# A change to a kernel

A Trainium2 kernel in Tile. Each change is traced through the code before it is run; then its result is given, and at the end why.

## The inputs

From the reference program:

~~~python
kernel_name = 'mk_prb_d1_jaxref_r4_92c536'
~~~

The reference program's inputs, by name, type and shape:

~~~text
L0_attn_x: float32 [4, 1024, 256]
L0_attn_W_qkv: float32 [256, 768]
L0_attn_b_qkv: float32 [768]
L0_attn_W_out: float32 [256, 256]
L0_attn_b_out: float32 [256]
L0_ffn_w_gate: float32 [16, 256]
L0_ffn_w1_e: float32 [16, 128, 256]
L0_ffn_w3_e: float32 [16, 128, 256]
L0_ffn_w2_e: float32 [16, 256, 128]
L0_ffn_w1_s: float32 [256, 256]
L0_ffn_w3_s: float32 [256, 256]
L0_ffn_w2_s: float32 [256, 256]
~~~

## The kernel

This version passes the check below. Parts that the changes do not touch are left out, as marked.

~~~python
from contextlib import ExitStack
import concourse.bass as bass
import concourse.tile as tile
from concourse import mybir
from concourse.masks import make_identity
from concourse._compat import with_exitstack
F32 = mybir.dt.float32
I32 = mybir.dt.int32
AF = mybir.ActivationFunctionType
ALU = mybir.AluOpType
AX = mybir.AxisListType
PSUM = bass.MemoryType.PSUM
P = 128
B, T, C = 4, 1024, 256
H, DH = 16, 16
NC_ = C // P
TT = T // P
NT = B * TT
NG = H // 4
E, F = 16, 128
FS = 256
G, EG = 4, 4
TOPK_G, TOPK = 2, 4
VS = DH + 1
VW = H * VS + 16
HALF = 512
QT = 4
SL = 256
R = SL // P
PAIRS = (NT * P * TOPK // P + E - 1 + R - 1) // R
TILES = PAIRS * R
SLOTS = TILES * P
WE = 2 * NC_ * F + C
STEPS = B * NG * 2 * TT
PROJECT = 29
ROUTE_FROM = 9
PUT_FROM = 33
TILES_FROM = 98
SHARED = ((10, 36),)
GET_AHEAD = 3
FILL_FROM, FILLS = 9, 8
FFN_AHEAD = 3
@with_exitstack
def kernel_body(
    ctx: ExitStack,
    tc: tile.TileContext,
    x: bass.AP,
    w_qkv: bass.AP,
    b_qkv: bass.AP,
    w_out: bass.AP,
    b_out: bass.AP,
    w_gate: bass.AP,
    w1: bass.AP,
    w3: bass.AP,
    w2: bass.AP,
    w1s: bass.AP,
    w3s: bass.AP,
    w2s: bass.AP,
    cos: bass.AP,
    sin: bass.AP,
    out: bass.AP,
):
    nc = tc.nc
    xf = x.rearrange("b t c -> (b t) c")
    outf = out.rearrange("b t c -> (b t) c")
    keep = ctx.enter_context(tc.tile_pool(name="keep", bufs=1))
    dram = ctx.enter_context(tc.tile_pool(name="dram", bufs=1, space=bass.MemoryType.DRAM))
    banks = ctx.enter_context(tc.tile_pool(name="banks", bufs=8, space=PSUM))
    k = Kit(tc, banks)
    k.ident = keep.tile([P, P], F32, name="ident")
    make_identity(nc, k.ident)
    power = keep.tile([P, QT], F32, name="power")
    nc.gpsimd.memset(power, -0.5)
    k.slot_i = keep.tile([P, NT, TOPK], I32, name="slot_i")
    k.wk = keep.tile([P, NT, TOPK], F32, name="wk")
    k.tile_e = keep.tile([P, TILES], I32, name="tile_e")
    wqkv_sb = keep.tile([P, NC_, 3 * C + E], F32, name="wqkv_sb")
    bqk_sb = keep.tile([P, 2 * C], F32, name="bqk_sb")
    bv_sb = keep.tile([P, NC_], F32, name="bv_sb")
    wout_sb = keep.tile([P, NC_, C], F32, name="wout_sb")
    cos_sb = keep.tile([P, TT, DH], F32, name="cos_sb")
    sin_sb = keep.tile([P, TT, DH], F32, name="sin_sb")
    k.bo_sb = keep.tile([P, C], F32, name="bo_sb")
    k.w1s_sb = keep.tile([P, NC_, FS], F32, name="w1s_sb")
    k.w3s_sb = keep.tile([P, NC_, FS], F32, name="w3s_sb")
    k.w2s_sb = keep.tile([P, FS // P, C], F32, name="w2s_sb")
    k.xnd = dram.tile([NT * P, C], F32, name="xnd")
    k.xnTd = dram.tile([B, P, NC_, T], F32, name="xnTd")
    k.xs = dram.tile([SLOTS, C], F32, name="xs")
    k.ys = dram.tile([SLOTS, C], F32, name="ys")
    k.we = dram.tile([E * P, WE], F32, name="we")
    k.acc = dram.tile([NT * P, C], F32, name="acc")
    k.xf, k.outf = xf, outf
    att = Attention(ctx, k, wqkv_sb, bqk_sb, bv_sb, wout_sb, cos_sb, sin_sb)
    k.xnTp = ctx.enter_context(tc.tile_pool(name="xnTp", bufs=2))
    xnT = {}
    rt = tc.tile_pool(name="rt", bufs=1, side="right")
    rt_pool = rt.__enter__()
    logits = rt_pool.tile([P, NT, E], F32, name="logits", tag="logits")
    ff = ctx.enter_context(tc.tile_pool(name="ff", bufs=2))
    norm = Norm(k, att, ff, keep, logits, power)
    att.logits = logits
    wg_sb = wqkv_sb[:, :, 3 * C :]
    nc.scalar.dma_start(out=wg_sb, in_=w_gate.rearrange("(c p) e -> p c e", p=P))
    wg8 = keep.tile([P, NC_, P // E, E], F32, name="wg8")
    nc.scalar.copy(wg8, wg_sb.unsqueeze(2).to_broadcast([P, NC_, P // E, E]))
    norm.wg8 = wg8.rearrange("p c r e -> p c (r e)")
    nc.scalar.dma_start(out=k.bo_sb, in_=b_out.partition_broadcast(P))
    nc.scalar.dma_start(out=bv_sb, in_=b_qkv[2 * C :].rearrange("(c p) -> p c", p=P))
    norm.load(0)
    norm.load(1)
    k.sp(wqkv_sb[:, :, : 3 * C], w_qkv.rearrange("(c p) f -> p c f", p=P))
    k.sp(bqk_sb, b_qkv[: 2 * C].partition_broadcast(P))
    k.sp(cos_sb, cos.rearrange("(t p) d -> p t d", p=P))
    k.sp(sin_sb, sin.rearrange("(t p) d -> p t d", p=P))
    for q in range(2, NT // QT):
        norm.load(q)
    att.xnT = xnT = norm.xnT
    norm.first(0)
    norm.first(1)
    norm.turn(0, 0)
    norm.turn(0, 1)
    stats, powers = norm.stats_later()
    for t in range(TT + 2):
        if t in (2, 3):
            norm.turn(1, t - 2)
        if t == 3:
            norm.store(0)
            norm.store(1)
        if t < TT:
            att.product(0, t)
        if t >= 6:
            att.max_round(0, 0, 2 * (t - 6))
        if t >= 2:
            att.turn_unit(0, t - 2)
            for _ in range(7):
                if stats:
                    stats.pop(0)()
        if t < TT:
            att.rotate(0, t)
    assert not stats
    with tc.issue_after(k.rotary):
        for power_of in powers:
            power_of()
    norm.scale(2)
    for qt in range(4):
        att.max_round(0, 0, 2 * qt + 1)
    att.max_off(0, 0, 0)
    def weights():
        nc.scalar.dma_start(out=k.w1s_sb, in_=w1s.rearrange("(c p) f -> p c f", p=P))
        nc.scalar.dma_start(out=k.w3s_sb, in_=w3s.rearrange("(c p) f -> p c f", p=P))
        nc.scalar.dma_start(out=k.w2s_sb, in_=w2s.rearrange("(c p) h -> p c h", p=P))
        k.sp(wout_sb, w_out.rearrange("(c p) f -> p c f", p=P))
    def fill(n):
        if n == 0:
            k.zero = ff.tile([P, QT, C], F32, name="zero", tag="st")
            nc.gpsimd.memset(k.zero, 0.0)
        i0, i1 = n * PAIRS // FILLS, (n + 1) * PAIRS // FILLS
        ins = nc.scalar.dma_start(
            out=k.xs[i0 * SL : i1 * SL, :].rearrange("(i p r) c -> p i (r c)", p=P, r=R),
            in_=k.zero[:, :R, :].rearrange("p r c -> p (r c)").unsqueeze(1).to_broadcast(
                [P, i1 - i0, R * C]
            ),
        )
        tc.keep_in_program_order(ins)
    k.at_step = {1: weights}
    for n in range(FILLS):
        k.at_step[FILL_FROM + 2 * n] = lambda n=n: fill(n)
    of_e = k.we.rearrange("(e p) f -> p e f", p=P)
    def line_up(n):
        if n < 2 * NC_:
            i, c = divmod(n, NC_)
            w = (w1, w3)[i][c * P : (c + 1) * P, :].rearrange("p (e f) -> p e f", f=F)
            to = of_e[:, :, n * F : (n + 1) * F]
        else:
            w = w2.rearrange("p (e f) -> p e f", f=C)
            to = of_e[:, :, 2 * NC_ * F :]
        nc.scalar.dma_start(out=to, in_=w)
    for n in range(5):
        k.at_step[FILL_FROM + 2 * FILLS + 3 * n] = lambda n=n: line_up(n)
    beside = Beside(k, xnT, ff)
    routing_tensor = []
    routing = route(k, rt_pool, logits, routing_tensor)
    shared = beside.shared_units()
    n_put = NT * TOPK
    done = {"shared": 0}
    tiles, ex = None, None
    def pieces(step):
        nonlocal tiles
        now = norm.pieces(step, att.own(step))
        while routing_tensor:
            now.append(routing_tensor.pop(0))
        due = 0
        if SHARED[0][0] <= step:
            due = min(SHARED[0][1], 1 + (step - SHARED[0][0]) * 3 // 7)
        if tiles is not None and not tiles:
            due = min(len(shared), SHARED[0][1] + (step - TILES_FROM - PAIRS) * 2 // 5)
        while done["shared"] < due:
            now.append(shared[done["shared"]])
            done["shared"] += 1
        if step == TILES_FROM:
            tiles = beside.expert_units(ex.enter_context(ex_pool()))
        if tiles:
            now.append(tiles.pop(0))
            if not tiles:
                done["tiles"] = step
        return now
    def ex_pool():
        return tc.tile_pool(name="ex", bufs=2, side="right")
    def advance():
        nonlocal routing
        if routing is not None and next(routing, "end") == "end":
            routing = None
            rt.__exit__(None, None, None)
    ex = ExitStack()
    now = pieces(0)
    for step in range(STEPS):
        beside.tick()
        norm.moves(step)
        if step in k.at_step:
            with tc.issue_after(k.last_exp):
                k.at_step[step]()
        bits = []
        if routing is not None and step >= ROUTE_FROM:
            bits += [advance] * (1 if step >= PUT_FROM else 2 if k.ranking else 3)
        if step >= PUT_FROM and beside.put_next < n_put:
            assert k.slots_known
            bits[:0] = [beside.put] * 2
        if step > done.get("tiles", STEPS):
            if beside.got == 0:
                ex.close()
                beside.rows = att.rows = ctx.enter_context(
                    tc.tile_pool(name="gp", bufs=4, side="right")
                )
            for _ in range(2 if step < STEPS - 2 * TT else 1):
                bits += [beside.get, beside.add]
        then = pieces(step + 1) if step + 1 < STEPS else []
        att.step(now, bool(then), bits)
        now = then
    beside.flush()
    att.last_steps()
class Kit:
    def __init__(self, tc, banks):
        self.tc, self.nc, self.banks = tc, tc.nc, banks
        self.last_sp = self.last_exp = None
        self.ranking = self.slots_known = False
        self.summed = 0
    def pe(self, ins):
        self.tc.keep_in_program_order(ins)
    def bank(self, shape, name):
        return self.banks.tile(shape, F32, name=name, tag="b")
    def sp(self, out, in_):
        ins = self.nc.sync.dma_start(out=out, in_=in_)
        self.tc.keep_in_program_order(ins)
        self.last_sp = ins.ins
    def paced(self, ins):
        self.tc.add_manual_dep(
            ins,
            self.pace.name,
            mybir.DependencyInfo(mybir.DependencyClass.Sync, mybir.DependencyReason.DATA),
            reason="pace",
        )
    def rows(self, dram, t, n):
        return dram[t * P : (t + n) * P, :].rearrange("(t p) c -> p t c", p=P)
class Norm:
    def __init__(self, k, att, ff, keep, logits, power):
        self.k, self.nc, self.att, self.ff = k, k.nc, att, ff
        self.logits, self.power = logits, power
        self.less = keep.tile([P, NT], F32, name="less")
        self.sq = keep.tile([P, NT], F32, name="sq")
        self.x4, self.xnT, self.part, self.lg = {}, {}, {}, {}
        self.mv, self.rstd, self.off = {}, {}, {}
    def load(self, q):
        k, att = self.k, self.att
        if q < 2:
            self.x4[q] = att.one.tile([P, QT, C], F32, name=f"x4_{q}", tag=("oc", "acc")[q])
        elif q < 6:
            of = att.qT if q < 4 else att.kT
            if q % 2 == 0:
                of[1, 0] = att.three.tile(
                    [P, 2, T], F32, name=f"qkT_{q}", tag="qT" if q < 4 else "kT"
                )
            self.x4[q] = of[1, 0][:, q % 2, :].rearrange("p (i c) -> p i c", i=QT)
        else:
            self.x4[q] = self.ff.tile([P, QT, C], F32, name=f"x4_{q}", tag="st")
        k.sp(self.x4[q], k.rows(k.xf, q * QT, QT))
    def stats(self, q):
        nc, ff = self.nc, self.ff
        mv = self.mv[q] = ff.tile([P, QT, 2], F32, name=f"mv_{q}", tag="mv")
        for i in range(QT):
            st = ff.tile([P, nc.vector.BN_STATS_DIM], F32, name=f"st_{q}_{i}", tag="bn", bufs=4)
            nc.vector.bn_stats(out=st, in_=self.x4[q][:, i, :])
            nc.vector.bn_aggr(out=mv[:, i, :], in_=st)
        rstd = self.rstd[q] = ff.tile([P, QT], F32, name=f"rstd_{q}", tag="rstd", bufs=8)
        keep = self.k.tc.keep_in_program_order
        keep(nc.gpsimd.tensor_scalar_add(mv[:, :, 1], mv[:, :, 1], 1e-5))
        keep(nc.gpsimd.tensor_tensor(rstd, mv[:, :, 1], self.power, ALU.pow))
    def stats_later(self):
        nc, ff = self.nc, self.ff
        other = [
            self.att.pes.tile([P, HALF], F32, name=f"other_{i}", tag="es")[:, j * C : (j + 1) * C]
            for i in range(2)
            for j in range(2)
        ]
        out, powers = [], []
        def total(q, i):
            n = q * QT + i
            nc.scalar.activation(
                other[n % 2], self.x4[q][:, i, :], AF.Identity, accum_out=self.less[:, n : n + 1]
            )
        def square(q, i):
            n = q * QT + i
            nc.scalar.activation(
                other[2 + n % 2], self.x4[q][:, i, :], AF.Square,
                bias=self.less[:, n : n + 1], accum_out=self.sq[:, n : n + 1],
            )
        def mean(q):
            less = self.less[:, q * QT : (q + 1) * QT]
            nc.gpsimd.tensor_scalar_mul(less, less, -1.0 / C)
        keep = self.k.tc.keep_in_program_order
        def power(q):
            at = slice(q * QT, (q + 1) * QT)
            sq = self.sq[:, at]
            keep(nc.gpsimd.tensor_scalar(sq, sq, 1.0 / C, 1e-5, ALU.mult, ALU.add))
            rstd = self.rstd[q] = ff.tile([P, QT], F32, name=f"rstd_{q}", tag="rstd", bufs=8)
            keep(nc.gpsimd.tensor_tensor(rstd, sq, self.power, ALU.pow))
            off = self.off[q] = ff.tile([P, QT], F32, name=f"off_{q}", tag="off", bufs=6)
            keep(nc.gpsimd.tensor_tensor(off, self.less[:, at], rstd, ALU.mult))
        last = NT // QT
        for q in range(2, last + 1):
            if q < last:
                out += [lambda q=q, i=i: total(q, i) for i in range(QT)] + [lambda q=q: mean(q)]
            if q > 2:
                out += [lambda q=q, i=i: square(q - 1, i) for i in range(QT)]
                powers.append(lambda q=q: power(q - 1))
        return out, powers
    def first(self, q):
        nc = self.nc
        self.stats(q)
        for i in range(QT):
            x = self.x4[q][:, i, :]
            nc.vector.tensor_scalar(
                x, x, self.mv[q][:, i, 0:1], self.rstd[q][:, i : i + 1], ALU.subtract, ALU.mult
            )
    def scale(self, q):
        nc = self.nc
        for i in range(QT):
            x = self.x4[q][:, i, :]
            nc.scalar.activation(
                x, x, AF.Identity,
                bias=self.off[q][:, i : i + 1], scale=self.rstd[q][:, i : i + 1],
            )
    def store(self, q):
        k = self.k
        k.sp(k.rows(k.xnd, q * QT, QT), self.x4[q])
    def turn(self, q, pair):
        nc, k = self.nc, self.k
        b, hf = divmod(q, 2)
        if hf == 0 and pair == 0 and b < 2:
            self.xnT[b] = k.xnTp.tile([P, NC_, T], F32, name=f"xnT_{b}", tag="xnT")
        if pair == 0:
            if b < 2:
                self.part[q] = self.xnT[b][:, :, hf * HALF : (hf + 1) * HALF]
            else:
                self.part[q] = self.att.one.tile(
                    [P, NC_, HALF], F32, name=f"xnTq_{q}", tag=("oc", "acc")[hf]
                )
        pt = k.bank([P, NC_, 2, P], f"pt_{q}_{pair}")
        for i in range(2):
            for c in range(NC_):
                k.pe(
                    nc.tensor.transpose(
                        pt[:, c, i, :], self.x4[q][:, 2 * pair + i, c * P : (c + 1) * P], k.ident
                    )
                )
        nc.scalar.copy(
            self.part[q][:, :, pair * 2 * P : (pair + 1) * 2 * P],
            pt.rearrange("p c i n -> p c (i n)"),
        )
    def gate(self, q):
# ... lines 381 to 389 left out
        lg = self.ff.tile([P, R, C], F32, name=f"lg_{q}", tag="y", bufs=3)
        self.lg[q] = lg.rearrange("p r c -> p (r c)")
        nc.scalar.copy(self.lg[q], ps)
    def logits_of(self, q):
        nc, k = self.nc, self.k
        ps = k.bank([P, QT, P], f"plg_{q}")
        for i in range(QT):
            k.pe(nc.tensor.transpose(ps[:, i, :], self.lg[q][:, i * P : (i + 1) * P], k.ident))
        nc.vector.tensor_copy(self.logits[:, q * QT : (q + 1) * QT, :], ps[:, :, :E])
    def moves(self, step):
        k = self.k
        q = step + 3
        if q < NT // QT:
            with k.tc.issue_after(k.last_exp or k.pace):
                self.scale(q)
        if step + 2 < NT // QT:
            self.store(step + 2)
        if 4 <= step + 1 < NT // QT:
            b, hf = divmod(step + 1, 2)
            k.sp(k.xnTd[b][:, :, hf * HALF : (hf + 1) * HALF], self.part[step + 1])
    def pieces(self, step, own):
        out = []
        if step + 2 < NT // QT:
            out += [lambda: self.turn(step + 2, 0), lambda: self.turn(step + 2, 1)]
        if 2 <= step < NT // QT:
            out.append(lambda: self.logits_of(step))
        if own:
            out.append(own.pop(0))
        if 2 <= step + 1 < NT // QT:
            out.append(lambda: self.gate(step + 1))
        return out + own
def route(k, one, logits, tensor):
    nc = k.nc
# ... lines 423 to 425 left out
    def tile_(shape, name, tag=None, bufs=None):
        return one.tile(shape, F32, name=name, tag=tag or name, bufs=bufs)
    with k.tc.issue_after(k.rotary):
        before = tile_([P, P], "before")
# ... lines 430 to 436 left out
        step_i = one.tile([P, ns], I32, name="step_i")
# ... lines 438 to 440 left out
        tile_i = one.tile([P, TILES], I32, name="tile_i")
# ... lines 442 to 468 left out
    yield
    nc.vector.tensor_tensor(lo, s4[:, :, :, 0], s4[:, :, :, 1], ALU.min)
    yield
    best = tile_([P, 3, n], "best", tag="msk")
    gs, g2, g3 = best[:, 0, :], best[:, 1, :], best[:, 2, :]
    nc.vector.tensor_tensor(gs, hi[:, :, 0], hi[:, :, 1], ALU.max)
    nc.vector.tensor_tensor(g2, hi[:, :, 0], hi[:, :, 1], ALU.min)
    yield
    nc.vector.tensor_tensor(g3, lo[:, :, 0], lo[:, :, 1], ALU.max)
# ... lines 478 to 480 left out
    def rank(dst, vals, m, tag, eng):
        for d in range(1, m):
            ge = tile_([P, NT, m - d], f"ge_{tag}_{d}", tag="ge", bufs=2)
            nc.vector.tensor_tensor(ge, vals[:, :, : m - d], vals[:, :, d:], ALU.is_ge)
            eng.tensor_tensor(dst[:, :, d:], dst[:, :, d:], ge, ALU.add)
            eng.tensor_tensor(dst[:, :, : m - d], dst[:, :, : m - d], ge, ALU.subtract)
            yield
# ... lines 488 to 494 left out
    def each(a):
        return a.rearrange("p t g -> p (t g)").unsqueeze(2).to_broadcast([P, n, EG])
    m3 = msk.rearrange("p t (g e) -> p (t g) e", g=G)
    s3 = sc.rearrange("p t (g e) -> p (t g) e", g=G)
# ... lines 499 to 508 left out
    sel = tile_([P, NT, E], "sel", tag="msk")
    nc.vector.tensor_single_scalar(sel, rk, float(TOPK), op=ALU.is_lt)
    yield
    flat = sel.rearrange("p t e -> p (t e)")
# ... lines 513 to 515 left out
    def by_tile():
        ps = k.bank([P, nb, P], "per_ps")
        for b in range(nb):
            k.pe(
                nc.tensor.matmul(
                    ps[:, b, :], lhsT=flat[:, b * P : (b + 1) * P], rhs=ones, start=True, stop=True
                )
            )
        nc.scalar.copy(per, ps)
        tensor.append(add_up)
# ... lines 526 to 554 left out
    tensor.append(by_tile)
    while not ahead:
        yield
    yield
# ... lines 559 to 591 left out
    def take(vals, dst):
        for i in range(TOPK):
            of = tile_([P, NT, E], f"of_{i}", tag="ge", bufs=2)
            nc.vector.scalar_tensor_tensor(of, rk, float(i), vals, ALU.is_equal, ALU.mult)
            yield
            nc.vector.tensor_reduce(out=dst[:, :, i], in_=of, axis=AX.X, op=ALU.add)
            yield
    slot_k = tile_([P, NT, TOPK], "slot_k", tag="allow")
    yield from take(slot, slot_k)
    nc.vector.tensor_copy(k.slot_i, slot_k)
    k.slots_known = True
    yield
    ended = [tile_([P, TILES], f"ended_{i}") for i in range(2)]
    nc.gpsimd.memset(ended[0], 0.0)
    for e in range(E):
        nc.vector.scalar_tensor_tensor(
            ended[(e + 1) % 2], tile_f, end[:, e : e + 1], ended[e % 2], ALU.is_ge, ALU.add
        )
        yield
    nc.vector.tensor_single_scalar(tile_f, ended[E % 2], float(E - 1), op=ALU.min)
    nc.vector.tensor_copy(k.tile_e, tile_f)
    yield
    wk = k.wk
    yield from take(sc, wk)
    wsum = tile_([P, NT], "wsum")
    nc.vector.tensor_reduce(out=wsum, in_=wk, axis=AX.X, op=ALU.add)
    nc.vector.tensor_scalar_add(wsum, wsum, 1e-6)
    yield
    nc.vector.reciprocal(wsum, wsum)
    yield
    nc.vector.tensor_tensor(wk, wk, wsum.unsqueeze(2).to_broadcast([P, NT, TOPK]), ALU.mult)
class Beside:
    def __init__(self, k, xnT, ff):
        self.k, self.nc, self.tc, self.xnT, self.ff = k, k.nc, k.tc, xnT, ff
        self.rows4, self.held, self.later = {}, [], []
        self.got = self.put_next = 0
        self.back = {1}
        self.yg = self.sum = None
    def tick(self):
        due, self.later = self.later, []
        for f in due:
            f()
    def flush(self):
        while self.later or self.held:
            if self.held:
                self.add()
            self.tick()
    def hidden(self, xT, ws, tag):
        nc, k = self.nc, self.k
        ph = k.bank([P, 2, SL], f"ph_{tag}")
        share = SL // len(ws)
        for n in range(2):
            for r, w in enumerate(ws):
                at = slice(r * share, (r + 1) * share)
                for c in range(NC_):
                    k.pe(
                        nc.tensor.matmul(
                            ph[:, n, at], lhsT=w[n][:, c, :], rhs=xT[:, c, at],
                            start=(c == 0), stop=(c == NC_ - 1),
                        )
                    )
        th = self.ff.tile([P, SL], F32, name=f"th_{tag}", tag="th")
        nc.scalar.activation(th, ph[:, 0, :], AF.Tanh, scale=0.5)
        nc.vector.scalar_tensor_tensor(th, th, 1.0, ph[:, 0, :], ALU.add, ALU.mult)
        gu = self.ff.tile([P, SL], F32, name=f"gu_{tag}", tag="gu", bufs=3)
        nc.vector.tensor_tensor(gu, th, ph[:, 1, :], ALU.mult)
        return gu
    def shared_units(self):
        units = []
        for blk in range(NT * P // SL):
            units += self.shared_block(blk)
        return units
    def shared_block(self, blk):
        k, nc = self.k, self.nc
        b, at = divmod(blk * SL, T)
        st = {"gu": []}
        def first(c):
            def run():
                if c == 0:
                    st["x"] = self.ff.tile([P, R, C], F32, name=f"xb_{blk}", tag="y", bufs=3)
                    k.sp(st["x"], k.rows(k.xf, blk * R, R))
                    nc.gpsimd.tensor_tensor(
                        st["x"], st["x"], k.bo_sb.unsqueeze(1).to_broadcast([P, R, C]), ALU.add
                    )
                if at == 0 and c == 0:
                    self.want(b)
                fs = slice(c * P, (c + 1) * P)
                st["gu"].append(
                    self.hidden(
                        self.xnT[b][:, :, at : at + SL],
                        [(k.w1s_sb[:, :, fs], k.w3s_sb[:, :, fs])], f"s{blk}_{c}",
                    )
                )
            return run
        def last():
            po = k.bank([P, R, C], f"pso_{blk}")
            for r in range(R):
                for c in range(FS // P):
                    k.pe(
                        nc.tensor.matmul(
                            po[:, r, :],
                            lhsT=st["gu"][c][:, r * P : (r + 1) * P],
                            rhs=k.w2s_sb[:, c, :],
                            start=(c == 0), stop=(c == FS // P - 1),
                        )
                    )
            nc.vector.scalar_tensor_tensor(st["x"], po, 0.5, st["x"], ALU.mult, ALU.add)
            self.later.append(lambda: k.sp(k.rows(k.acc, blk * R, R), st["x"]))
        return [first(0), first(1), last]
    def want(self, b):
        for n in range(1, B):
            if n not in self.back and n <= b + 1:
                self.reload(n)
    def reload(self, b):
        k = self.k
        self.back.add(b)
        self.xnT[b] = k.xnTp.tile([P, NC_, T], F32, name=f"xnTb_{b}", tag="xnT")
        k.sp(self.xnT[b], k.xnTd[b])
    def fetch(self, q):
        k = self.k
        self.rows4[q] = self.ff.tile([P, QT, C], F32, name=f"rows_{q}", tag="st")
        k.sp(self.rows4[q], k.rows(k.xnd, q * QT, QT))
    def put(self):
        k, nc, tc = self.k, self.nc, self.tc
        i = self.put_next
        self.put_next += 1
        t, kk = divmod(i, TOPK)
        q = t // QT
        if i == 0:
            self.fetch(0)
            self.fetch(1)
        elif i % (QT * TOPK) == 0 and q + 1 < NT // QT:
            self.fetch(q + 1)
        put = nc.gpsimd.indirect_dma_start(
            out=k.xs,
            out_offset=bass.IndirectOffsetOnAxis(ap=k.slot_i[:, t, kk : kk + 1], axis=0),
            in_=self.rows4[q][:, t % QT, :],
            in_offset=None,
        )
        k.paced(put.ins)
        tc.add_to_no_dep_group("put", put.ins)
        tc.declare_no_dep(put.ins, group="put", reason="rows of their own")
    def expert_units(self, ex):
        k, nc, tc = self.k, self.nc, self.tc
        got, xTs, gus = {}, {}, {}
        def load(i):
            with tc.issue_after(k.last_sp):
                xg = ex.tile([P, R, C], F32, name=f"xg_{i}", tag="xg")
                nc.sync.dma_start(
                    out=xg, in_=k.xs[i * SL : (i + 1) * SL, :].rearrange("(r p) c -> p r c", r=R)
                )
                w = ex.tile([P, R, WE], F32, name=f"w_{i}", tag="w", bufs=3)
                for r in range(R):
                    n = i * R + r
                    e = nc.sync.value_load(k.tile_e[0:1, n : n + 1], min_val=0, max_val=E - 1)
                    last = nc.sync.dma_start(out=w[:, r, :], in_=k.we[bass.ds(e * P, P), :])
            k.last_sp = last.ins
            got[i] = (xg, w)
        def turn(i):
            xg = got[i][0]
            pt = k.bank([P, NC_, R, P], f"ext_{i}")
            for c in range(NC_):
                for r in range(R):
                    k.pe(nc.tensor.transpose(pt[:, c, r, :], xg[:, r, c * P : (c + 1) * P], k.ident))
            xT = self.ff.tile([P, QT, C], F32, name=f"xT_{i}", tag="st")
            xTs[i] = xT[:, :NC_, :]
            nc.scalar.copy(xTs[i], pt.rearrange("p c r n -> p c (r n)"))
        def outer(i):
            py = k.bank([P, R, C], f"exy_{i}")
            for r in range(R):
                k.pe(
                    nc.tensor.matmul(
                        py[:, r, :], lhsT=gus[i][:, r * P : (r + 1) * P],
                        rhs=got[i][1][:, r, 2 * NC_ * F :], start=True, stop=True,
                    )
                )
            y = self.ff.tile([P, R, C], F32, name=f"y_{i}", tag="y", bufs=3)
            nc.scalar.activation(y, py, AF.Copy, scale=0.5)
            self.later.append(
                lambda: k.sp(
                    k.ys[i * SL : (i + 1) * SL, :].rearrange("(r p) c -> p r c", r=R), y
                )
            )
        def gate_and_up(i):
            gu = 2 * NC_ * F
            return [
                got[i][1][:, r, :gu].rearrange("p (n c f) -> n p c f", n=2, c=NC_) for r in range(R)
            ]
        def pair_of(i):
            def run():
                if i == 0:
                    for n in range(FFN_AHEAD - 1):
                        load(n)
                    turn(0)
                if i:
                    outer(i - 1)
                if i + FFN_AHEAD - 1 < PAIRS:
                    load(i + FFN_AHEAD - 1)
                if i + 1 < PAIRS:
                    turn(i + 1)
                gus[i] = self.hidden(xTs[i], gate_and_up(i), f"r{i}")
            return run
        return [pair_of(i) for i in range(PAIRS)] + [lambda: outer(PAIRS - 1)]
    def get(self):
        k, nc, tc = self.k, self.nc, self.tc
        if self.got == NT * TOPK:
            return
        t, kk = divmod(self.got, TOPK)
        self.got += 1
        if kk == 0:
            self.yg = self.rows.tile([P, TOPK, C], F32, name=f"yg_{t}", tag="yg", bufs=3)
            self.sum = self.rows.tile([P, 1, C], F32, name=f"sum_{t}", tag="sum")
            k.sp(self.sum, k.rows(k.acc, t, 1))
        get = nc.gpsimd.indirect_dma_start(
            out=self.yg[:, kk, :],
            out_offset=None,
            in_=k.ys,
            in_offset=bass.IndirectOffsetOnAxis(ap=k.slot_i[:, t, kk : kk + 1], axis=0),
        )
        k.paced(get.ins)
        self.held.append((t, kk, self.yg, self.sum))
    def add(self):
        k, nc = self.k, self.nc
        if len(self.held) <= GET_AHEAD and self.got < NT * TOPK:
            return
        if not self.held:
            return
        t, kk, yg, sm = self.held.pop(0)
        nc.vector.scalar_tensor_tensor(
            sm[:, 0, :], yg[:, kk, :], k.wk[:, t, kk : kk + 1], sm[:, 0, :], ALU.mult, ALU.add
        )
        if kk == TOPK - 1:
            to = k.acc if t >= NT - TT else k.outf
            def store():
                k.sp(k.rows(to, t, 1), sm)
                k.summed = t + 1
            self.later.append(store)
class Attention:
    def __init__(self, ctx, k, wqkv_sb, bqk_sb, bv_sb, wout_sb, cos_sb, sin_sb):
        tc = k.tc
        nc = self.nc = k.nc
        self.k = k
        self.wqkv_sb, self.bqk_sb, self.bv_sb, self.wout_sb = wqkv_sb, bqk_sb, bv_sb, wout_sb
        self.cos_sb, self.sin_sb = cos_sb, sin_sb
        one = self.one = ctx.enter_context(tc.tile_pool(name="at1", bufs=1))
        self.two = ctx.enter_context(tc.tile_pool(name="at2", bufs=2))
        self.three = ctx.enter_context(tc.tile_pool(name="at3", bufs=3))
        self.pes = ctx.enter_context(tc.tile_pool(name="at_e", bufs=10))
        self.pads = []
        for i in range(2):
            pad = one.tile([P, 2 * H, 32], F32, name=f"pad_{i}")
            nc.gpsimd.memset(pad, 0.0)
            nc.gpsimd.memset(pad[:, H:, DH : DH + 1], 1.0)
            self.pads.append(pad)
        self.mxs = []
        for i in range(3):
            mx = one.tile([P, 4, 4, 32], F32, name=f"mx_{i}")
            nc.gpsimd.memset(mx, 0.0)
            self.mxs.append(
                (mx[:, :, :, DH : DH + 1], one.tile([P, 4, 4, 1], F32, name=f"mx2_{i}"), mx)
            )
        self.mx_at = 0
        self.qT, self.kT, self.vv, self.q2, self.mx_of, self.o_tok = {}, {}, {}, {}, {}, {}
        self.av, self.accs, self.stores = {}, {}, []
        self.groups = [(b, g) for b in range(B) for g in range(NG)]
        self.at = 0
        self.late, self.then = [], []
    def project_unit(self, b, t):
        self.product(b, t)
        self.rotate(b, t)
    def product(self, b, t):
        nc, k = self.nc, self.k
        if t == 0:
            for gp in range(2):
                if (b, gp) in self.qT:
                    continue
                self.qT[b, gp] = self.three.tile([P, 2, T], F32, name=f"qT_{b}_{gp}", tag="qT")
                self.kT[b, gp] = self.three.tile([P, 2, T], F32, name=f"kT_{b}_{gp}", tag="kT")
            self.vv[b] = self.two.tile([P, TT, VW], F32, name=f"vv_{b}", tag="vv")
            ones = self.vv[b][:, :, : H * VS].rearrange("p t (h d) -> p t h d", d=VS)
            nc.gpsimd.memset(ones[:, :, :, DH:], 1.0)
            nc.gpsimd.memset(self.vv[b][:, :, H * VS :], 1.0)
        n0 = t * P
        ps = [k.bank([P, HALF], f"pqk_{b}_{t}"), k.bank([P, C + E], f"pv_{b}_{t}")]
        for half, w in ((0, HALF), (1, C if b else C + E)):
            for c in range(NC_):
                k.pe(
                    nc.tensor.matmul(
                        ps[half][:, :w],
                        lhsT=self.xnT[b][:, c, n0 : n0 + P],
                        rhs=self.wqkv_sb[:, c, half * HALF : half * HALF + w],
                        start=(c == 0),
                        stop=(c == NC_ - 1),
                    )
                )
        if b == 0:
            qk, rot = [
                self.pes.tile([P, HALF], F32, name=f"{n}_{b}_{t}", tag="es").rearrange(
                    "p (h d) -> p h d", d=DH
                )
                for n in ("qk", "rot")
            ]
        else:
            qk, rot = [
                self.two.tile([P, 2 * H, DH], F32, name=f"{n}_{b}_{t}", tag=n, bufs=1)
                for n in ("qk", "rot")
            ]
        nc.vector.tensor_tensor(qk.rearrange("p h d -> p (h d)"), ps[0], self.bqk_sb, ALU.add)
        nc.scalar.copy(
            self.vv[b][:, t, : H * VS].rearrange("p (h d) -> p h d", d=VS)[:, :, :DH],
            ps[1][:, :C].rearrange("p (h d) -> p h d", d=DH),
        )
        if b == 0:
            nc.scalar.copy(self.logits[:, t, :], ps[1][:, C:])
        self.qk = qk, rot
    def rotate(self, b, t):
        nc, (qk, rot) = self.nc, self.qk
        hd = DH // 2
        eng = nc.vector if b == 0 and t % 2 == 0 else nc.gpsimd
        pad = self.pads[t % 2]
        for d0, s0 in ((0, hd), (hd, 0)):
            eng.tensor_tensor(
                rot[:, :, d0 : d0 + hd],
                qk[:, :, s0 : s0 + hd],
                self.sin_sb[:, t, d0 : d0 + hd].unsqueeze(1).to_broadcast([P, 2 * H, hd]),
# ... lines 917 to 922 left out
    def fold(self):
        nc, k = self.nc, self.k
        ps = k.bank([P, C], "pbv")
        same = self.two.tile([P, NC_, P], F32, name="bv_same", tag="rot", bufs=1)
# ... lines 927 to 973 left out
    def max_off(self, b, g, qh):
# ... lines 975 to 984 left out
        self.q2[b, g, qh] = self.three.tile([P, HALF], F32, name=f"q2_{b}_{g}_{qh}", tag="q2")
# ... lines 986 to 991 left out
    def exp_one(self, b, g, s, j):
# ... lines 993 to 1005 left out
        e = self.pes.tile([P, HALF], F32, name=f"es_{b}_{g}_{s}_{j}", tag="es")
        k.last_exp = nc.scalar.activation(e, ps, AF.Exp, scale=DH**-0.5).ins
        return e
    def av_part(self, half):
        nc, k = self.nc, self.k
        b, g, s, es, part = self.late[0]
        qh, kc = divmod(s, TT)
        if kc == 0 and part == 0:
            self.av[b, g, qh] = k.bank([P, HALF], f"av_{b}_{g}_{qh}")
        av = self.av[b, g, qh]
        cols = slice(0, HALF) if half == 2 else slice(half * SL, (half + 1) * SL)
        for j in range(4):
            h = 4 * g + j
            k.pe(
                nc.tensor.matmul(
# ... lines 1021 to 1023 left out
                    start=(kc == 0),
                    stop=(kc == TT - 1 and half > 0),
                )
            )
        self.late[0][4] += 1 + half // 2
        if self.late[0][4] < 2:
            return
        self.late.pop(0)
        if kc == TT - 1:
            oT = self.one.tile([P, HALF], F32, name=f"oT_{b}_{g}_{qh}", tag="oT")
            nc.scalar.copy(oT, av)
            self.then.append(lambda: self.normalise(b, g, qh, oT))
    def normalise(self, b, g, qh, oT):
        nc, k = self.nc, self.k
        if (b, qh) not in self.o_tok:
            self.o_tok[b, qh] = self.one.tile([P, 4, C], F32, name=f"ot_{b}_{qh}", tag=f"ot{qh}")
# ... lines 1040 to 1046 left out
        rd = self.two.tile([P, 4, 4], F32, name=f"rd_{b}_{g}_{qh}", tag="rd")
# ... lines 1048 to 1054 left out
    def fetch_acc(self, b, qh):
        k = self.k
        t1 = b * TT + qh * 4 + 4
        assert b + 1 < B or k.summed >= t1
        if b + 1 < B or qh == 0:
            self.accs[b, qh] = self.one.tile([P, 4, C], F32, name=f"acc_{b}_{qh}", tag="acc")
        else:
            self.accs[b, qh] = self.rows.tile([P, 4, C], F32, name=f"acc_{b}_{qh}", bufs=1)
        k.sp(self.accs[b, qh], k.rows(k.acc, b * TT + qh * 4, 4))
    def finish(self, b, qh):
        nc, k = self.nc, self.k
        oc = self.one.tile([P, NC_, 4, P], F32, name=f"oc_{b}_{qh}", tag="oc")
        def turn():
            for c in range(NC_):
                pt = k.bank([P, 4, P], f"pf_{b}_{qh}_{c}")
                for i in range(4):
                    k.pe(
                        nc.tensor.transpose(
                            pt[:, i, :], self.o_tok[b, qh][:, i, c * P : (c + 1) * P], k.ident
                        )
                    )
                nc.scalar.copy(oc[:, c], pt)
        def product():
            acc = self.accs[b, qh]
            for pr in range(2):
# ... lines 1080 to 1092 left out
                nc.vector.tensor_tensor(part, part, py, ALU.add)
            to = k.outf if b == B - 1 else k.acc
            self.stores.append(lambda: k.sp(k.rows(to, b * TT + qh * 4, 4), acc))
        return turn, product
    def max_round(self, b, g, s):
        for j in range(4):
            self.max_one(b, g, s, j)
    def projects(self, at):
        b, r = divmod(at + B * NG * 2 * TT - PROJECT, NG * 2 * TT)
        b -= B - 1
        return (b, r // 2) if b < B and b > 0 and r < 2 * TT and r % 2 == 0 else None
    def own(self, at):
        n, s = divmod(at, 2 * TT)
        b, g = self.groups[n]
        out = []
        if n == 0 and s < 7:
            for r in (s,) if s < 6 else (6, 7):
                out.append(lambda r=r: self.max_round(b, g, TT + r))
        if at == 9:
            out.append(self.fold)
        if s == (7 if n == 0 else 2):
            out.append(lambda: self.max_off(b, g, 1))
        if s == 10 and n + 1 < len(self.groups):
            out.append(lambda: self.max_off(*self.groups[n + 1], 0))
        if s % 8 == 3 and at > 3:
            out.append(lambda: self.then.pop(0)())
        if self.projects(at):
            out.append(lambda: self.project_unit(*self.projects(at)))
        if self.projects(at - 3):
            out.append(lambda: self.turn_unit(*self.projects(at - 3)))
        if g == 0 and b > 0 and s == 5:
            self.parts = self.finish(b - 1, 1)
            out.append(self.parts[0])
        last = 13 if b + 1 < B else 14
        if g == NG - 1 and s == last:
            self.parts = self.finish(b, 0)
            out.append(self.parts[0])
        if g == 0 and b > 0 and s == 6 or g == NG - 1 and s == last + 1:
            out.append(self.parts[1])
        return out
    def step(self, units, more, bits):
        k = self.k
        n, s = divmod(self.at, 2 * TT)
        self.at += 1
        b, g = self.groups[n]
        nxt = self.groups[n + 1] if n + 1 < len(self.groups) else None
        while self.stores:
            self.stores.pop(0)()
        bits, n_bits, hooks = list(bits), len(bits), 0
        def hook(ins):
            nonlocal hooks
            k.pace = ins
            hooks += 1
            with k.tc.issue_after(ins):
                while bits and 4 * (n_bits - len(bits)) < n_bits * hooks:
                    bits.pop(0)()
        def between():
            for unit in units:
                unit()
            if self.late and self.late[0][4]:
                self.av_part(1)
        es = [None] * 4
        for first in range(2):
            for j in range(4):
# ... lines 1157 to 1160 left out
                elif j % 2 == first:
                    es[j] = self.exp_one(b, g, s, j)
                else:
                    self.max_one(*nxt, s, j)
                    hook(k.pace)
            if first == 0:
                between()
        if self.late:
            whole = more or nxt is None or self.late[0][2] % TT == 0
            self.av_part(2 if whole else 0)
        self.late.append([b, g, s, es, 0])
        if g == NG - 1:
            if s == (7 if b + 1 < B else 12):
                self.fetch_acc(b, 0)
            if s == 15 and b + 1 < B:
                self.fetch_acc(b, 1)
    def last_steps(self):
        b = B - 1
        self.fetch_acc(b, 1)
        while self.late:
            self.av_part(1 if self.late[0][4] else 2)
        while self.stores:
            self.stores.pop(0)()
        while self.then:
            self.then.pop(0)()
        for turn_or_product in self.finish(b, 1):
            turn_or_product()
        while self.stores:
            self.stores.pop(0)()
def _rope_tables():
    import numpy as np
    d = np.arange(0, DH, 2, dtype=np.float32) / np.float32(DH)
    inv = (np.float32(1.0) / np.power(np.float32(10000.0), d)).astype(np.float32)
    f = np.arange(T, dtype=np.float32)[:, None] * inv[None, :]
    c, s = np.cos(f), np.sin(f)
    return (
        np.concatenate([c, c], axis=1).astype(np.float32),
        np.concatenate([-s, s], axis=1).astype(np.float32),
    )
def kernel(**inputs):
# ... lines 1201 to 1203 left out
    def a(name):
        return np.asarray(inputs["L0_" + name])
    cos, sin = _rope_tables()
    given = {
# ... lines 1208 to 1224 left out
    for name, v in given.items():
        v = np.ascontiguousarray(v)
        arrays[f"in_{name}_dram"] = v
        args.append(
            nc.dram_tensor(
# ... lines 1230 to 1232 left out
    args.append(nc.dram_tensor("out_0_dram", (B, T, C), F32, kind="ExternalOutput").ap())
    with tile.TileContext(nc) as tc:
        kernel_body(tc, *args)
    r = run_bass_kernel_spmd(nc, [arrays], core_ids=[0])
    return r.results[0]["out_0_dram"]
~~~

## The check

Each version is built for the chip and then run in the instruction-level simulator with its race detector on. The run must end, and the outputs must be finite and agree with the reference within bounds. A version can fail by a data race, a semaphore race, a deadlock, NaN or inf, wrong values, a read of memory that it has not written, or a refusal by the build. The simulator fills memory that was never written with NaN and refuses most reads of bytes that still belong to an earlier tile. Tile gives a tile its slot at its first write; tiles of one tag take their slots in the order in which the code first writes them, while other ready work may be reordered; a deadlock over slots is found when the kernel is built.

## Change 1, to the kernel above

~~~diff
--- before.py
+++ after.py
@@ -35,8 +35,9 @@
 PROJECT = 29
 ROUTE_FROM = 9
 PUT_FROM = 33
-TILES_FROM = 98
-SHARED = ((10, 36),)
+PUT_MORE = 46
+TILES_FROM, TILE_STEPS = 81, 98
+SHARED_FROM, SHARED_FIRST = 10, 36
 GET_AHEAD = 3
 FILL_FROM, FILLS = 9, 8
 FFN_AHEAD = 3
@@ -183,7 +184,7 @@
     routing = route(k, rt_pool, logits, routing_tensor)
     shared = beside.shared_units()
     n_put = NT * TOPK
-    done = {"shared": 0}
+    done = {"shared": 0, "halves": 0}
     tiles, ex = None, None
     def pieces(step):
         nonlocal tiles
@@ -191,17 +192,20 @@
         while routing_tensor:
             now.append(routing_tensor.pop(0))
         due = 0
-        if SHARED[0][0] <= step:
-            due = min(SHARED[0][1], 1 + (step - SHARED[0][0]) * 3 // 7)
+        if SHARED_FROM <= step:
+            due = min(SHARED_FIRST, 1 + (step - SHARED_FROM) * 3 // 7)
         if tiles is not None and not tiles:
-            due = min(len(shared), SHARED[0][1] + (step - TILES_FROM - PAIRS) * 2 // 5)
+            due = min(len(shared), SHARED_FIRST + (step - TILES_FROM - TILE_STEPS) * 2 // 5)
         while done["shared"] < due:
             now.append(shared[done["shared"]])
             done["shared"] += 1
         if step == TILES_FROM:
             tiles = beside.expert_units(ex.enter_context(ex_pool()))
         if tiles:
-            now.append(tiles.pop(0))
+            due = 1 + (step - TILES_FROM) * (2 * PAIRS) // TILE_STEPS
+            while tiles and done["halves"] < due:
+                now.append(tiles.pop(0))
+                done["halves"] += 1
             if not tiles:
                 done["tiles"] = step
         return now
@@ -225,7 +229,7 @@
             bits += [advance] * (1 if step >= PUT_FROM else 2 if k.ranking else 3)
         if step >= PUT_FROM and beside.put_next < n_put:
             assert k.slots_known
-            bits[:0] = [beside.put] * 2
+            bits[:0] = [beside.put] * (2 if step < PUT_MORE else 3)
         if step > done.get("tiles", STEPS):
             if beside.got == 0:
                 ex.close()
@@ -713,6 +717,8 @@
         k.sp(self.rows4[q], k.rows(k.xnd, q * QT, QT))
     def put(self):
         k, nc, tc = self.k, self.nc, self.tc
+        if self.put_next == NT * TOPK:
+            return
         i = self.put_next
         self.put_next += 1
         t, kk = divmod(i, TOPK)
@@ -777,7 +783,7 @@
             return [
                 got[i][1][:, r, :gu].rearrange("p (n c f) -> n p c f", n=2, c=NC_) for r in range(R)
             ]
-        def pair_of(i):
+        def around(i):
             def run():
                 if i == 0:
                     for n in range(FFN_AHEAD - 1):
@@ -789,9 +795,15 @@
                     load(i + FFN_AHEAD - 1)
                 if i + 1 < PAIRS:
                     turn(i + 1)
+            return run
+        def inner(i):
+            def run():
                 gus[i] = self.hidden(xTs[i], gate_and_up(i), f"r{i}")
             return run
-        return [pair_of(i) for i in range(PAIRS)] + [lambda: outer(PAIRS - 1)]
+        units = []
+        for i in range(PAIRS):
+            units += [around(i), inner(i)]
+        return units + [lambda: outer(PAIRS - 1)]
     def get(self):
         k, nc, tc = self.k, self.nc, self.tc
         if self.got == NT * TOPK:
~~~

### Trace

1. The diff, in order.
 - Constants: `PUT_MORE = 46` is new; `TILES_FROM` goes from 98 to 81; `TILE_STEPS = 98` is new; `SHARED` becomes two scalars, 10 and 36.
 - `pieces`: the shared pacing is renamed, its tail is rebased on `TILES_FROM + TILE_STEPS`, and expert units are appended by a `halves` count. Tags involved: "y", "gu", "th", "st", "xg", "w" and the PSUM tag "b".
 - Puts: 2 a step, then 3 from step 46. They touch `xs`, the "st" rows and `slot_i`.
 - `put`: an early return at 128.
 - `expert_units`: `pair_of` is split into `around` and `inner`, giving 145 units.

2. Sizes. `PAIRS` = (128 + 15 + 1) // 2 = 72, `TILES` = 144, `STEPS` = 256. Units = 2·72 + 1 = 145. `due = 1 + (step - 81) * 144 // 98` gives 1 at step 81, 1 + 7056 // 98 = 73 at step 130, 143 at step 178 and 145 at step 179. No step adds more than two. The list empties in `pieces(179)`, so `done["tiles"]` = 179 and gets start at step 180.

3. Does the split change the expert data flow? `around(0)` loads 0 and 1, turns 0, loads 2 and turns 1; `inner(0)` fills `gus[0]`. `around(1)` runs `outer(0)`, which reads `gus[0]`. At 71, `around` runs `outer(70)` only, `inner(71)` follows, and the last lambda runs `outer(71)`. Each factory binds its own i. The instruction order is that of `pair_of`, with other units able to fall between the halves. Every name has its writer.

4. Are all puts issued before the first load from `xs`? Steps 33 to 45 issue 26; steps 46 to 79 issue 34·3 = 102; the total is 128 at step 79. The `hook` condition empties three bits by its third call and four by its fourth. The printed branch calls it four times. The first `load` is issued in step 81, so the reads of `xs` follow every put in program order and get their dependency on them. The "put" group relaxes puts among themselves only.

5. Do the rows survive the faster puts? At i = 16q, `fetch(q + 1)` takes a "st" slot of two. `rows_{q-1}` had its last put at i = 16q − 1, issued earlier. `rows_7` is last read at step 79, before `xT_0` in step 81. Thereafter `xT_{i+1}` is written in `around(i)` after `inner(i-1)` has read `xT_{i-1}`. No other "st" user remains.

6. Is routing finished before the ex pool opens in step 80 and before `tile_e` is read in step 81? The assert requires `slots_known` by step 33. After it come 1 + 16 + 1 + 8 + 2 yields, about 28 advances, at one a step from step 33: the end is near step 62 at the latest. `rt` is closed by then, so ex takes the right side alone, and `k.tile_e` is written. The weight line-up, `FILL_FROM + 2 * FILLS + 3 * n`, ends at step 37.

7. New overlap: shared units reach 36 at step 92 (1 + 82·3 // 7 = 36), while expert units start at 81. Can "gu", with 3 slots, deadlock? In code order a shared block holds two gu tiles until its `last`, and one expert gu lives from `inner(i)` to `outer(i)` in `around(i+1)`. `inner(i+1)` comes after that `outer`, so three are live at most. This needs slots from a free pool rather than strict rotation, since a shared gu may outlive several expert ones. The av bank is evidence for a free pool: it is held over eight steps while `exp_one` and others take more than eight banks of the same 8-slot tag, with the PE in program order. A fixed rotation would hang there. The three slots suffice.

8. "y", also 3 slots, in steps 81 to 92. `xb_blk` lives from `first(0)` to its store at the tick after `last`; shared units go at most one a step, so the next xb load follows that store on the SP queue. Expert y is at most one a step, and its store is queued at the next tick. The worst moment is one xb, one y being stored and one y being written: three. The awaited store always precedes the waiting write. "th" is used within one `hidden` and holds nothing across units.

9. "xg" and "w". `xg_{i+2}` reuses the slot of `xg_i`, read by `turn(i)` in `around(i-1)`. `w_{i+2}` reuses that of `w_{i-1}`, last read by `outer(i-1)` earlier in the same `around(i)`. No release depends on a later unit.

10. PSUM: py, pt and ph are evacuated by ScalarE or VectorE instructions issued beside them, and two halves together ask no more than one former pair. Each `start=True` matmul group closes before the next begins in its bank. The Trainium skill says a `first_mm` clears the bits of the whole bank over the written quadrants, not its data, so finished slices such as `ph[:, 0, :]` keep their sums. The split leaves these sequences whole.

11. Closing the ex pool. `inner(71)` and the last `outer` run in step 179. The tick of step 180 issues the final `ys` store before `ex.close()` and the first `get`, so gets follow all writes of `ys`.

12. Are the gets late? Steps 180 to 239 give 120, steps 240 to 247 the last 8. Adds lag by 3: add 112 comes with get 115 at step 237, and the tick at 238 sets `summed` to 28. `fetch_acc(3, 0)` is at step 15·16 + 12 = 252 and needs 28. After get 128 at step 247, 125 adds are done; 248, 249 and 250 finish, and tick 251 sets 32, which `last_steps` needs. The gets of steps 240 to 247 need `hook` calls where `nxt is None`, and that branch is left out. `hook` stores its argument in `k.pace`, which would be idle if only `k.pace` were ever passed, and the `else 1` count is written for those steps.

13. Accumulator order. Tail shared units: 36 + (step − 179)·2 // 5 reaches 48 at step 209; the sum load of t = 24 is at get 96, step 228. For t = 16 it is get 64, step 212, after `finish(2, 1)` stores near step 199. `fetch_acc(2, 0)` at step 183 reads rows of blocks 8 to 11, complete by step 93. The xnT reload timing is unchanged.

14. Weighing. No place reaches a failure. The riskiest new access is an expert gu or y taking a slot while a shared block is open; it closes on `outer(i - 1)` preceding `inner(i)` and on the stores queued at the tick. The remaining doubt is the unseen last-group branch of `step`, which must now carry eight gets. The forecast is a pass.

Verdict before the run: it passes the check (chance of passing: 82 in 100).

### Result

The version passed the check. It also gave the right result on a Trainium2 chip.

## Why change 1 passed

A near version produced NaN or inf:

~~~text
NonfiniteError: acc_88 has 65536 nan elements, 50%
~~~

From that version to this one:

~~~diff
--- before.py
+++ after.py
@@ -38,5 +38,5 @@
 PUT_MORE = 46
 TILES_FROM, TILE_STEPS = 81, 98
-SHARED_FROM, SHARED_FIRST = 10, 28
+SHARED_FROM, SHARED_FIRST = 10, 36
 GET_AHEAD = 3
 FILL_FROM, FILLS = 9, 8
~~~

The place most easily broken is the supply of `k.acc` to attention. `fetch_acc(2, 0)` is issued in step 2·64 + 48 + 7 = 183 and reads four tiles of `k.acc`, rows 2048 to 2559, which shared blocks 8 and 9 write. Expert units run until step 179, and only then does `if tiles is not None and not tiles:` release shared units beyond `SHARED_FIRST`. Whatever step 183 reads must therefore be almost all done beforehand.

With `SHARED_FIRST` at 36, `min(SHARED_FIRST, 1 + (step - SHARED_FROM) * 3 // 7)` reaches 36 at step 92. That is twelve whole blocks, 0 to 11, the last stored at the tick of step 93; batch 2 is complete, including blocks 10 and 11 for `fetch_acc(2, 1)` at step 191.

With 28, only blocks 0 to 8 and one unit of block 9 are done. Block 9's `last` is unit 30, and 28 + (step − 179)·2 // 5 reaches 30 at step 184, its store later still. The fetch at 183 finds block 9 unwritten: 256 of 512 rows, 256·256 = 65536 elements, the 50% of the message. A count of 65536 at 50% means 131072 elements, which is what this fetch moves; `acc_88` is likely `k.acc`, whose tile is named `acc`, as the fetch reads it. The rule comes from the code, with the check's NaN fill of unwritten memory; Tile orders a read only after writes already issued.

The trace in hindsight. The forecast was right. Step 13 decided it: it set the shared blocks beside `fetch_acc(2, 0)` and found them done by step 93. One clause there is false: "reads rows of blocks 8 to 11". The fetch takes 4 tiles, 512 rows, blocks 8 and 9; blocks 10 and 11 belong to `fetch_acc(2, 1)` at step 191. Step 14 ranked the "gu" and "y" slots as riskiest, while the near run broke on the `k.acc` supply.

Step 12 rested on left-out lines of `step` for the last group, and step 7 on an inference about slot choice. The pass settles both for this schedule: the late gets ran and no slot deadlock was found at build.

To carry over. When units are rescheduled around a long block of other work, count how many must be finished before that block for the fetches that fall at or just after its end. Here 36 covers every shared block that `fetch_acc` reads for batch 2, while 28 leaves block 9 to the few units released after step 179, which come too late for the fetch at 183.
